# A change to a kernel

A Trainium2 kernel in raw Bass. Each change is traced through the code before it is run; then its result is given, and at the end why.

## The inputs

From the reference program:

~~~python
kernel_name = 'mk_flamingo_gated_d4_seqx_r8_90d912'
~~~

The reference program's inputs, by name, type and shape:

~~~text
x: float32 [8, 256, 128]
ctx_1024: float32 [8, 256, 128]
mask_Bx1xSxS2_ik1: int32 [8, 1, 256, 256]
mask_BxS2_bk0: bool [8, 256]
g_xattn: float32 [4]
g_ffn: float32 [4]
L0_xattn_adj: float32 [256, 256]
L0_xattn_Wq: float32 [128, 128]
L0_xattn_bq: float32 [128]
L0_xattn_Wk: float32 [128, 128]
L0_xattn_bk: float32 [128]
L0_xattn_Wv: float32 [128, 128]
L0_xattn_bv: float32 [128]
L0_xattn_Wo: float32 [128, 128]
L0_xattn_bo: float32 [128]
L0_ffn_tile_sigs: float32 [8, 128]
L0_ffn_W: float32 [8, 128, 128]
L0_ffn_b: float32 [8, 128]
L1_xattn_Wq: float32 [128, 128]
L1_xattn_Wk: float32 [128, 128]
L1_xattn_Wv: float32 [128, 128]
L1_xattn_Wo: float32 [128, 128]
L1_xattn_q_norm_w: float32 [8]
L1_xattn_k_norm_w: float32 [8]
L1_ffn_wi: float32 [512, 128]
L1_ffn_bi: float32 [512]
L1_ffn_wo: float32 [128, 512]
L1_ffn_bo: float32 [128]
L1_ffn_lora_A: float32 [8, 16, 128]
L1_ffn_lora_B: float32 [8, 512, 16]
L1_ffn_gate_w: float32 [8, 128]
L1_ffn_gate_b: float32 [8]
L2_xattn_rms_scale: float32 [128]
L2_xattn_q_w: float32 [4, 128, 32]
L2_xattn_kv_w: float32 [2, 1, 128, 32]
L2_xattn_out_w: float32 [4, 32, 128]
L2_ffn_Wr: float32 [8, 128]
L2_ffn_W1: float32 [8, 128, 512]
L2_ffn_b1: float32 [8, 512]
L2_ffn_Wo: float32 [512, 128]
L2_ffn_bo: float32 [128]
L2_ffn_gamma: float32 [128]
L2_ffn_beta: float32 [128]
L3_xattn_Wq: float32 [128, 128]
L3_xattn_bq: float32 [128]
L3_xattn_Wk: float32 [128, 128]
L3_xattn_bk: float32 [128]
L3_xattn_Wv: float32 [128, 128]
L3_xattn_bv: float32 [128]
L3_xattn_Wo: float32 [128, 128]
L3_xattn_bo: float32 [128]
L3_ffn_scores: float32 [512, 8]
L3_ffn_expert_weights: float32 [512, 2]
L3_ffn_top_experts: int32 [512, 2]
L3_ffn_w1: float32 [128, 1024]
L3_ffn_w2: float32 [1024, 128]
~~~

## The kernel

This version passes the check below. Parts that the changes do not touch are left out, as marked.

~~~python
from contextlib import ExitStack
import concourse.bass as bass
from concourse import mybir
F32 = mybir.dt.float32
BF16 = mybir.dt.bfloat16
I32 = mybir.dt.int32
U32 = mybir.dt.uint32
U8 = mybir.dt.uint8
ALU = mybir.AluOpType
ACT = mybir.ActivationFunctionType
AX = mybir.AxisListType
P = 128
BATCH = 8
SEQ = 256
NT = SEQ // P
ROWS = 4
HEADS = 16
HD = P // HEADS
MQ, MD = 4, 32
E = 8
RANK = 16
FF = 512
FT = FF // P
FF3 = 1024
FT3 = FF3 // P
STK = 64
TERMS = 6
KD = TERMS * HD
NEG = -1.0e30
FILL = -2.3819763e+38
SUBLAYERS = 8
TAIL_ROWS = 2
GROUP = 8
STACKS, WIDES, PROBS, BANKS = 3, 2, 4, 7
COLS = 32
LANES = P // COLS
EARLY = 4 + 2 * LANES
SETS = HEADS // LANES
def columns(parts):
    at, out = 0, {}
    for name, n in parts:
        out[name] = (at, n)
        at += n
    return out, at
PACKS = {
# ... lines 46 to 59 left out
SMALL = [("bf0", P), ("b1_f2", FF), ("part", 3)]
PICKS = [("sel", E * P), ("pick1", P), ("pick2", P)]
SPREADS = [("o", P // 2), ("r", P // 2), ("o2", P // 2), ("r2", P // 2)]
LATE_PACKS = ["c1", "c2", "c3", "c4"]
WHERE = {}
WIDTH = {}
# ... lines 66 to 68 left out
SMALL_COLS, SMALL_W = columns(SMALL)
PICK_COLS, PICK_W = columns(PICKS)
SPREAD_COLS, SPREAD_W = columns(SPREADS)
def row_steps(row):
    def keys(l):
        if l > 3:
            return [[]] * 5
        wide = l != 2
        return [[("kv", l, row)], [("k_turn", l, row)] if l == 1 else [], [("k_mid", l, row)] if wide else [],
                [("k_low", l, row)] if wide else [], [("k_flip", l, row, g) for g in range(2 if wide else 1)]]
# ... lines 79 to 105 left out
AHEAD = 2
COST = {"load": [("SP", .1), ("PE", .4), ("ACT", .27), ("DVE", 1.55), ("POOL", .7)], "mask": [("SP", .1)], "fetch": [("SP", .2)],
        "fold": [("ACT", .4), ("DVE", 3.1), ("PE", 0), ("POOL", 0)],
        "bias": [("POOL", 3.95), ("PE", .95), ("ACT", .48)],
        "kv": [("PE", 1), ("DVE", .66), ("ACT", .74)], ("kv", 1): [("PE", 1), ("DVE", 3.04), ("POOL", 5.5)],
        ("kv", 2): [("PE", .5), ("DVE", 2.2)],
        "k_turn": [("DVE", .34), ("ACT", .74)], "k_mid": [("DVE", .34), ("ACT", .52)], "k_low": [("DVE", .34)],
        "k_flip": [("PE", .6), ("ACT", .92)], ("k_flip", 2): [("PE", .42), ("ACT", .26)],
        "stats": [("DVE", 1.17), ("POOL", .68)], ("stats", 2): [("DVE", 1.17), ("POOL", 2.6)], "plus": [("POOL", .7)],
        "norm": [("DVE", .51)], "flip": [("PE", .42), ("ACT", .27)],
        "query": [("PE", .55), ("DVE", .45), ("ACT", .74)], ("query", 1): [("PE", .55), ("DVE", 2.66), ("POOL", 5.4)],
        ("query", 2): [("PE", .55), ("DVE", 2.84)],
        "q_turn": [("DVE", .34), ("ACT", .74)], "q_mid": [("DVE", .34), ("ACT", .52)], "q_low": [("DVE", .34)],
        "q_flip": [("PE", .6), ("ACT", .92)], ("q_flip", 2): [("PE", 1.5), ("ACT", .97)],
        "max": [("PE", .5), ("DVE", 1.13)], ("max", 0): [("PE", .85), ("DVE", 1.13)], ("max", 1): [("PE", .75), ("DVE", .87)],
        ("max", 2): [("PE", 2.3), ("DVE", 1.13)],
        "shift": [("DVE", .59)], ("shift", 2): [("DVE", .1)], "shift_flip": [("PE", .4), ("ACT", .28), ("SP", .3)],
        "attend": [("PE", .4), ("ACT", .92)], ("attend", 0): [("PE", .4), ("DVE", 1.13), ("ACT", 1.13)],
        ("attend", 1): [("PE", .35), ("ACT", .71), ("POOL", .6)], ("attend", 2): [("PE", 1.7), ("ACT", .92)],
        "weigh": [("PE", 1.03)], ("weigh", 1): [("PE", .82)], ("weigh", 2): [("PE", 1.9)], "divide": [("ACT", .49)],
        "o_flip": [("PE", 1.03), ("DVE", 2.13)], ("o_flip", 2): [("DVE", 2.13)], "mix": [("PE", .5), ("DVE", .4)],
        "route": [("PE", .55), ("DVE", 1.67)], ("route", 1): [("PE", .45), ("DVE", .5), ("ACT", .15)], "gate": [("DVE", 2.6)],
# ... lines 128 to 134 left out
PLACING = 0.45
LANDS = {"load": 4, "mask": 4, "fetch": 4, "shift_flip": 3.4, "store": 2}
HOP = {"PE": .32, "DVE": .14, "ACT": .16, "POOL": .12, "SP": .1}
BEGINS, CONSTS = 18, 36
ENGINES = ["PE", "DVE", "ACT", "POOL", "SP"]
def phases(s):
    own = COST.get(s[:2], COST[s[0]])
    if s[0] == "attend" and s[1] != 2 and s[3] == 0:
        own = [(e, us + PLACING) if e == "ACT" else (e, us) for e, us in own]
    return own
def starts_after(s, eng):
    kind, l, row = s[:3]
    part = s[3] if len(s) > 3 else None
    own = [e for e, _ in phases(s)]
    i = own.index(eng)
    def of(kind, l, *p):
        return (kind, l, row, *p)
# ... lines 152 to 163 left out
    if eng == "PE":
        last = 1 if l != 2 else 0
        out += {"kv": [(of("load", 0), "ACT")],
                "k_flip": [(of("kv", 2), "DVE") if l == 2 else (of("k_low", l), "DVE")],
                "flip": [(of("norm", l), "DVE")],
                "query": [(of("flip", l), "ACT")],
                "q_flip": [(of("query", 2), "DVE") if l == 2 else (of("q_low", l), "DVE")],
                "max": [(of("q_flip", l, last), "ACT"), (of("k_flip", l, last), "ACT")] + ([(of("bias", 0), "POOL")] if l == 0 else []),
                "shift_flip": [(of("shift", l), "DVE")],
                "attend": [(of("shift_flip", l), "SP")],
                "weigh": [(of("attend", l, 2 * (part or 0) + n), "POOL" if l == 1 else "ACT") for n in range(2)],
# ... lines 175 to 205 left out
    kind, l, row = s[:3]
# ... lines 207 to 222 left out
def psum_uses(s):
    kind, l = s[:2]
    at = s[1:]
    uses = {
# ... lines 227 to 229 left out
        "k_flip": [("kT_ps", "one", "kT")],
        "flip": [("xT_ps", "one", "xT")],
        "query": [("q_ps", "one", "q_in")],
        "q_flip": [("qT_ps", "one" if l != 2 else "two", "qT")],
        "max": [("max_ps", "two", "max")],
        "shift_flip": [("shift_ps", "one", "shiftT")],
        "attend": [("scores_ps", "two", "biased" if l == 0 else "probs")],
# ... lines 237 to 248 left out
def signals(s, eng):
# ... lines 250 to 271 left out
                "inner": ["h0"], "again": ["h1"], "deep": ["ht"]}[kind]
    if eng == "POOL":
        return {"fold": [], "load": ["ctx_rms"], "bias": ["bias", "bias_hi"], "kv": ["k_rms"], "query": ["q_rms"],
                "stats": ["rstd"] + (["rms"] if l == 2 else []), "plus": ["x_bias"], "attend": ["masked"],
                "again": ["h_sum"], "lift": ["y_res"], "outer": ["y_rstd"]}[kind]
    return []
class Plan:
    def __init__(self, rings):
        self.rings = rings
        self.orders = {e: [] for e in ENGINES}
        self.home, self.freed_by, self.value = {}, {}, {}
        self.place()
        count = {}
        for eng, order in self.orders.items():
            for s in order:
                for stage in signals(s, eng):
                    count[stage] = count.get(stage, 0) + 1
                    self.value[(stage, *s[1:])] = count[stage]
        self.names = sorted(count)
# ... lines 291 to 307 left out
        at = {n: 0 for n in queues}
# ... lines 309 to 386 left out
        self.time = max(ended.values())
def build(nc, dram, out):
    plan = Plan({"one": BANKS, "probs": PROBS, "wide": WIDES, "stack": STACKS, "turn": 1})
    with ExitStack() as ctx:
        def sb(name, shape, dt=F32):
            return ctx.enter_context(nc.sbuf_tensor(name, shape, dt))
        def each(name, shape, dt=F32):
            return [sb(f"{name}_row{b}", shape, dt) for b in range(ROWS)]
# ... lines 395 to 398 left out
        def W(name):
            n, a, w = WHERE[name]
            return pack[n][:, a:a + w]
        def biases(name):
            a, w = SMALL_COLS[name]
            return small_parts[:, a:a + w]
# ... lines 405 to 432 left out
        qT = each("qT", [P, 8, SEQ], BF16)
        kT = each("kT", [P, 8, SEQ], BF16)
        v = each("v", [P, NT, P])
        mrow8 = each("mrow8", [MD + 1, SEQ], U8)
        cst = each("cst", [P, NT, 6])
        cmv = each("cmv", [P, NT, 2])
        crms = each("crms", [P, NT])
        st = each("st", [P, NT, 6])
        mv = each("mv", [P, NT, 2])
        rstd = each("rstd", [P, NT])
        rms = each("rms", [P, NT])
# ... lines 444 to 448 left out
        k2 = each("k2", [P, NT, MD])
        v2 = each("v2", [P, NT, MD])
        nm2 = each("nm2", [P, NT, MQ])
        mT2 = each("mT2", [8, P])
# ... lines 453 to 467 left out
        q2 = [t[:, :, :].rearrange("p t (h d) -> p t h d", h=MQ) for t in brief]
        uT = [t[:, :, :].rearrange("p t d -> p (t d)") for t in qf]
        um = biasT
        weighed_sb = biasT
        q2T = [t[0:MD + 2, :, :].rearrange("p j q -> p (j q)").bitcast(F32).rearrange("p (h q) -> p h q", h=MQ) for t in qT]
        k2T = [t[0:MD + 2, 0:2, :].rearrange("p j q -> p (j q)").bitcast(F32) for t in kT]
        stacks = [sb(f"stack{i}", [P, NT * HEADS, 8, HD], BF16) for i in range(STACKS)]
        wides = [sb(f"wide{i}", [P, E, SEQ]) for i in range(WIDES)]
        probs = [sb(f"probs{i}", [P, 2, 512]) for i in range(PROBS)]
        vpad = sb("vpad", [P, NT, HEADS, COLS])
        ones = sb("ones", [P, COLS])
        picks = probs[0][0:16, :, :].rearrange("p r n -> p (r n)"), probs[1][0:16, :, :].rearrange("p r n -> p (r n)")
        small, rest = (t[0:3 * E, :, :].rearrange("p r n -> p (r n)") for t in (probs[2], probs[1]))
        banks = ctx.enter_context(nc.psum_tensor("banks", [P, BANKS * 512], F32))
        pv = ctx.enter_context(nc.psum_tensor("pv", [P, 512], F32))
        const_in = ctx.enter_context(nc.semaphore("const_in"))
        late_in = ctx.enter_context(nc.semaphore("late_in"))
        early_in = ctx.enter_context(nc.semaphore("early_in"))
        setup_zero = ctx.enter_context(nc.semaphore("setup_zero"))
        setup_act = ctx.enter_context(nc.semaphore("setup_act"))
        setup_dve = ctx.enter_context(nc.semaphore("setup_dve"))
        setup_pool = ctx.enter_context(nc.semaphore("setup_pool"))
        sem = {}
        for name in plan.names:
            sem[name] = ctx.enter_context(nc.semaphore(name))
        for b in range(ROWS):
            for name in ("x_in", "ctx_in", "mask_in", "row_in", "shift_in", "stored"):
                sem[name, b] = ctx.enter_context(nc.semaphore(f"{name}{b}"))
        sem["dve"] = ctx.enter_context(nc.semaphore("dve_done"))
        sem["act"] = ctx.enter_context(nc.semaphore("act_done"))
        sem["pool"] = ctx.enter_context(nc.semaphore("pool_done"))
        class Chain:
            def __init__(self, eng, s):
                self.eng, self.s, self.n = eng, s, 0
            def mark(self, ins):
                ins.then_inc(self.s, 1)
                self.n += 1
            def link(self, ins):
                self.mark(ins)
                self.eng.wait_ge(self.s, self.n)
        def shift_at(row, l):
            per = [16 * (2 if n == 2 else 4) for n in range(4)]
            return row // ROWS * sum(per) + sum(per[:l + 1])
        def x_from(s):
            kind, l, row = s[:3]
            if kind == "stats" and l == 0:
                return None
            if kind == "store":
                return ("x_fed", 3, row) if row < TAIL_ROWS else ("x_mixed", 3, row)
            return ("x_mixed", l - 4, row) if l >= 4 else ("x_fed", l - 1, row)
        def turn_before(l, row):
            ended = [t for t in plan.orders["ACT"] if t[0] == "divide"]
            i = ended.index(("divide", l, row))
            return ("sums", *ended[i - 1][1:]) if i else None
        with nc.Block() as block:
            @block.sync
            def _(sp):
                sp.dma_start(pack["c0"][:, :], dram["c0"]).then_inc(early_in, 16)
                sp.dma_start(picks[0], dram["picks"][:, 0:E * P]).then_inc(early_in, 16)
                sp.dma_start(picks[1][:, 0:2 * P], dram["picks"][:, E * P:PICK_W]).then_inc(early_in, 16)
                sp.dma_start(small[:, 0:SMALL_W], dram["small"]).then_inc(early_in, 16)
                sp.wait_ge(setup_zero, 1)
                for j in range(2):
                    for c in range(LANES):
                        row, head = COLS * c + j * (HD + 1), LANES * j + c
                        sp.dma_start(spreads[row:row + HD + 1, :], dram["spreads"][head * (HD + 1):(head + 1) * (HD + 1), 0:P]).then_inc(early_in, 16)
            @block.scalar
            def _(act):
                act.wait_ge(early_in, 16 * EARLY)
                act.activation(tg[:, :], W("g"), ACT.Tanh).then_inc(setup_act, 1)
                act.activation(wq0s[:, :], W("wq0"), ACT.Copy, scale=HD ** -0.5)
                act.activation(bq0s[:, :], W("bq0"), ACT.Copy, scale=HD ** -0.5)
                act.activation(selb[:, :], picks[0][0:E, :], ACT.Copy)
                act.activation(pickb[:, :], picks[1][:, 0:2 * P], ACT.Copy)
                for n in LATE_PACKS:
                    act.dma_start(pack[n][:, :], dram[n]).then_inc(const_in, 16)
                for i in range(2):
                    act.dma_start(late[i][:, :], dram["late"][:, i * FF3:(i + 1) * FF3]).then_inc(late_in, 16)
# ... lines 546 to 564 left out
                nc.vector.tensor_copy(identb[:, :], W("ident"))
# ... lines 566 to 585 left out
        def programs(block):
            def at(stage, s):
                return plan.value[(stage, *s[1:])]
            def bank(use, s):
                ring, i = plan.home[(use, *s[1:])]
                return banks[:, i * 512:(i + (2 if ring == "two" else 1)) * 512]
            def claim(eng, use, s):
                for stage in plan.freed_by[(use, *s[1:])]:
                    eng.wait_ge(sem[stage[0]], plan.value[stage])
            def came(row):
                return 16 * (row // ROWS + 1)
            def heads(t):
                return t[:, :, :].rearrange("p t (h d) -> p (t h) d", d=HD)
            def rope_products(ch, n, f, r, t2, ss):
                H2 = HD // 2
                V = nc.vector
                f4, r4, t4 = (t[:, :, :].rearrange("p t (h d) -> p t h d", d=HD) for t in (f, r, t2))
                ch.link(V.tensor_tensor(heads(r), heads(f), heads(f), ALU.mult))
                ch.link(V.tensor_reduce(ss[:, :], heads(r), AX.X, ALU.add))
                V.tensor_scalar(ss[:, :], ss[:, :], 1.0 / HD, 1e-10, ALU.mult, ALU.add).then_inc(sem[f"{n}_var"], 1)
                ch.mark(V.tensor_tensor(r4, f4, wc[n][:, :, None, :].to_broadcast([P, NT, HEADS, HD]), ALU.mult))
                ch.mark(V.tensor_tensor(t4[:, :, :, 0:H2], f4[:, :, :, H2:HD], ws[n][:, :, None, 0:H2].to_broadcast([P, NT, HEADS, H2]), ALU.mult))
                ch.link(V.tensor_tensor(t4[:, :, :, H2:HD], f4[:, :, :, 0:H2], ws[n][:, :, None, H2:HD].to_broadcast([P, NT, HEADS, H2]), ALU.mult))
                V.tensor_tensor(r[:, :, :], r[:, :, :], t2[:, :, :], ALU.add).then_inc(sem[f"{n}_prod"], 1)
            def parts(src, stack, lo, hi):
                return nc.scalar.activation(stack[:, :, lo:hi, :], heads(src)[:, :, None, :].to_broadcast([P, NT * HEADS, hi - lo, HD]), ACT.Copy)
            def stack_transposes(pe, ps, src, g):
                dst = ps[:, :].bitcast(BF16)
                for jj in range(4):
                    for t in range(NT):
                        hh = t * HEADS + 2 * (4 * g + jj)
                        ins = pe.transpose(dst[:, jj * SEQ + t * P:jj * SEQ + (t + 1) * P],
                                           src[:, hh:hh + 2, :, :].rearrange("p h g d -> p (h g d)"), identb[:, :])
                return ins
            def held(ring, use, s):
                return ring[plan.home[(use, *s[1:])][1]]
            def half_turn(dve, ch, f, tmp, dst, cname, sname, nh):
                c = W(cname).rearrange("p (t d) -> p t d", t=NT)
                sn = W(sname).rearrange("p (t d) -> p t d", t=NT)
                H2 = MD // 2
                V = nc.vector
                shape = [P, NT, nh, H2]
                ch.mark(V.tensor_tensor(dst, f, c[:, :, None, :].to_broadcast([P, NT, nh, MD]), ALU.mult))
                ch.mark(V.tensor_tensor(tmp[:, :, :, 0:H2], f[:, :, :, H2:MD], sn[:, :, None, 0:H2].to_broadcast(shape), ALU.mult))
                ch.link(V.tensor_tensor(tmp[:, :, :, H2:MD], f[:, :, :, 0:H2], sn[:, :, None, H2:MD].to_broadcast(shape), ALU.mult))
                return V.tensor_tensor(dst, dst, tmp, ALU.add)
            @block.sync
            def _(sp):
                for s in plan.orders["SP"]:
                    kind, l, row = s[:3]
                    b = row % ROWS
                    if kind == "load":
                        if row >= ROWS:
                            done = ("flip", 7 if row - ROWS < TAIL_ROWS else 3, row - ROWS)
                            sp.wait_ge(sem["xT_ps"], at("xT_ps", done))
                        sp.dma_start(cx[b][:, :, :], dram["ctx"][row].rearrange("(t p) d -> p t d", p=P)).then_inc(sem["ctx_in", b], 16)
                    if kind == "mask":
                        msk = held(wides, "mask", s)[:, 0:NT, :].bitcast(I32)
                        claim(sp, "mask", s)
                        sp.dma_start(msk, dram["mask"][row].rearrange("(t p) k -> p t k", p=P)).then_inc(sem["mask_in", b], 16)
                    if kind == "fetch":
                        if row >= ROWS:
                            sp.wait_ge(sem["stored", b], came(row - ROWS))
                        sp.dma_start(x[b][:, :, :], dram["x"][row].rearrange("(t p) d -> p t d", p=P)).then_inc(sem["x_in", b], 16)
                        sp.dma_start(mrow8[b][MD:MD + 1, :], dram["mrow"][row:row + 1]).then_inc(sem["row_in", b], 16)
                    if kind == "shift_flip":
                        sp.wait_ge(sem["shiftT"], at("shiftT", s))
                        if l == 2:
                            for t in range(NT):
                                sp.dma_start(q2T[b][MD + 1:MD + 2, :, t * P:(t + 1) * P], mT2[b][MQ * t:MQ * t + MQ, :]).then_inc(sem["shift_in", b], 16)
                        else:
                            for r in range(2):
                                for part in range(2):
                                    at_row = STK * r + KD + part
                                    n = 16 * r + 8 * part
                                    sp.dma_start(qT[b][at_row:at_row + 1, :, :], mT[b][n:n + 8, :]).then_inc(sem["shift_in", b], 16)
                    if kind == "store":
                        stage, *of = x_from(s)
# ... lines 664 to 668 left out
            def _(pool):
                ch = Chain(pool, sem["pool"])
                def power(t, n):
                    return pool.tensor_tensor(t, t, neghalf[:, 0:n], ALU.pow)
                for s in plan.orders["POOL"]:
# ... lines 674 to 684 left out
                        pool.tensor_tensor(bias, bias, adj, ALU.add).then_inc(sem["bias"], 1)
                        pool.wait_ge(sem["bias"], at("bias", s))
# ... lines 687 to 693 left out
                    if kind == "stats":
                        pool.wait_ge(sem["var"], at("var", s))
                        power(rstd[b][:, :], NT).then_inc(sem["rstd"], 1)
                        if l == 2:
                            pool.wait_ge(sem["rstd"], at("rstd", s))
                            ch.link(pool.tensor_tensor(rms[b][:, :], rstd[b][:, :], rstd[b][:, :], ALU.mult))
                            ch.link(pool.tensor_tensor(rms[b][:, :], rms[b][:, :], mv[b][:, :, 1], ALU.mult))
                            ch.link(pool.tensor_scalar(rms[b][:, :], rms[b][:, :], 1e-6, 0.0, ALU.add, ALU.add))
                            ch.link(power(rms[b][:, :], NT))
                            pool.tensor_tensor(rstd[b][:, :], rms[b][:, :], rstd[b][:, :], ALU.mult).then_inc(sem["rms"], 1)
                    if kind == "plus":
                        pool.wait_ge(sem["var"], at("var", s))
                        add = {0: tbo[0], 3: tbo[3], 6: tbeta}.get(l)
                        src = add if add is not None else tbeta
                        pool.tensor_tensor(xb[b][:, :, :], x[b][:, :, :], src[:, None, :].to_broadcast([P, NT, P]), ALU.add).then_inc(sem["x_bias"], 1)
                    if kind == "query" and l == 1:
                        pool.wait_ge(sem["q_var"], at("q_var", s))
# ... lines 711 to 714 left out
                        pool.affine_select(diag, diag, [[0, 2], [0, NT], [1, P]], ALU.is_ge, 0.0, base=0, channel_multiplier=-1).then_inc(sem["masked"], 1)
# ... lines 716 to 727 left out
            def _(act):
                for s in plan.orders["ACT"]:
                    kind, l, row = s[:3]
                    b = row % ROWS
                    def evac(dst, use, cols, stage, **kw):
                        act.wait_ge(sem[use], at(use, s))
                        act.activation(dst, cols, ACT.Copy, **kw).then_inc(sem[stage], 1)
# ... lines 735 to 738 left out
                        act.activation(rms1[:, :], W("rms"), ACT.Copy, bias=1.0).then_inc(sem["folded_act"], 1)
# ... lines 740 to 760 left out
                        src = bank("kT_ps", s)[:, :].bitcast(BF16).rearrange("p (j k) -> p j k", j=4)
                        evac(kT[b][:, 4 * g:4 * g + 4, :], "kT_ps", src, "kT")
                    if kind == "k_flip" and l == 2:
                        evac(k2T[b][0:MD, :], "kT_ps", bank("kT_ps", s)[0:MD, 0:SEQ], "kT")
                    if kind == "flip":
                        evac(xT[b][:, :], "xT_ps", bank("xT_ps", s)[:, 0:SEQ], "xT")
                    if kind == "q_flip" and l != 2:
                        g = s[3]
                        src = bank("qT_ps", s)[:, :].bitcast(BF16).rearrange("p (j k) -> p j k", j=4)
                        evac(qT[b][:, 4 * g:4 * g + 4, :], "qT_ps", src, "qT")
                    if kind == "q_flip" and l == 2:
                        src = bank("qT_ps", s)[0:MD, :].rearrange("p (h q) -> p h q", h=MQ)
                        act.wait_ge(sem["qT_ps"], at("qT_ps", s))
                        act.activation(q2T[b][0:MD, 0:2, :], src[:, 0:2, :], ACT.Copy)
                        act.activation(q2T[b][0:MD, 2:4, :], src[:, 2:4, :], ACT.Copy).then_inc(sem["qT"], 1)
                    if kind == "shift_flip":
                        if l == 2:
                            evac(mT2[b][:, :], "shift_ps", bank("shift_ps", s)[0:8, 0:P], "shiftT")
                        else:
                            evac(mT[b][:, :], "shift_ps", bank("shift_ps", s)[0:32, 0:P].bitcast(BF16), "shiftT")
                    if kind == "attend":
                        if s[3] == 0 and l != 2:
                            act.wait_ge(sem["v"], at("v", ("kv", l, row)))
                            ended = turn_before(l, row)
                            if ended:
# ... lines 786 to 838 left out
            def _(pe):
                ident = W("ident")
                def mm(dst, lhsT, rhs, start=True, stop=True, **kw):
                    return pe.matmul(dst, lhsT, rhs, start=start, stop=stop, **kw)
                for s in plan.orders["PE"]:
# ... lines 844 to 856 left out
                        pe.wait_ge(sem["bias"], at("bias", s))
# ... lines 858 to 878 left out
                    if kind == "k_flip":
                        if l == 2:
                            pe.wait_ge(sem["k_rot"], at("k_rot", low))
                            claim(pe, "kT_ps", s)
                            for t in range(NT):
                                ins = pe.transpose(bank("kT_ps", s)[0:MD, t * P:(t + 1) * P], k2[b][:, t, :], ident)
                            ins.then_inc(sem["kT_ps"], 1)
                        else:
                            pe.wait_ge(sem["k_stack"], at("k_stack", low))
                            claim(pe, "kT_ps", s)
                            stack_transposes(pe, bank("kT_ps", s), held(stacks, "ks", low), s[3]).then_inc(sem["kT_ps"], 1)
                    if kind == "flip":
                        pe.wait_ge(sem["x_normed"], at("x_normed", s))
# ... lines 892 to 903 left out
                    if kind == "q_flip":
                        pe.wait_ge(sem["q_stack"], at("q_stack", low))
                        if l == 2:
                            claim(pe, "qT_ps", s)
                            for hh in range(MQ):
                                for t in range(NT):
                                    ins = pe.transpose(bank("qT_ps", s)[0:MD, hh * SEQ + t * P:hh * SEQ + (t + 1) * P],
                                                       q2[b][:, t, hh, :], ident)
                            ins.then_inc(sem["qT_ps"], 1)
                        else:
                            claim(pe, "qT_ps", s)
                            stack_transposes(pe, bank("qT_ps", s), held(stacks, "qs", low), s[3]).then_inc(sem["qT_ps"], 1)
                    if kind == "max":
                        part = s[3]
                        if part == 0:
                            last = 1 if l != 2 else 0
                            pe.wait_ge(sem["qT"], at("qT", ("q_flip", l, row, last)))
                            pe.wait_ge(sem["kT"], at("kT", ("k_flip", l, row, last)))
                            if l == 2:
                                pe.wait_ge(sem["mask_row"], at("mask_row", ("kv", l, row)))
                            if l == 0:
                                pe.wait_ge(sem["bias_hi"], at("bias_hi", ("bias", 0, row)))
                        claim(pe, "max_ps", s)
                        ps = bank("max_ps", s)[:, :].rearrange("p (i h k) -> p i h k", i=2, h=2)
                        if l == 2:
                            for h in range(MQ):
                                ins = mm(ps[:, h // 2, h % 2, :], q2T[b][0:MD + 1, h, part * P:(part + 1) * P], k2T[b][0:MD + 1, :])
                        else:
                            t, jp = part // 4, part % 4
                            kn = P if l == 1 and t == 0 else SEQ
# ... lines 934 to 956 left out
                    if kind == "attend":
                        part = s[3]
                        if part == 0:
                            pe.wait_ge(sem["shift_in", b], shift_at(row, l))
                        claim(pe, "scores_ps", s)
                        ps = bank("scores_ps", s)
                        for r in range(2):
                            for k in range(NT):
                                if l == 2:
                                    ins = mm(ps[:, r * 512 + k * SEQ:r * 512 + (k + 1) * SEQ], k2T[b][:, k * P:(k + 1) * P],
                                             q2T[b][:, 2 * part + r, :])
                                    continue
                                rows = slice(STK * r, STK * r + KD + 2)
                                q0 = P if l == 1 and k == 1 else 0
# ... lines 971 to 974 left out
                    if kind == "weigh":
# ... lines 976 to 990 left out
                        for k in range(NT):
                            q0 = P if l == 1 and k == 1 else 0
                            for c in range(LANES):
                                rows = slice(COLS * c, COLS * (c + 1))
                                rhs = pr[c // 2][:, c % 2, k * SEQ:k * SEQ + SEQ - q0]
                                if l == 2:
                                    mm(pv[rows, 0:SEQ], v2[b][:, k, :], rhs, start=(k == 0), stop=(k == NT - 1), skip_group_check=True)
                                else:
                                    ins = mm(pv[rows, g * SEQ + q0:(g + 1) * SEQ], vpad[:, k, LANES * part + c, :], rhs,
                                             start=(j == 0 and k == 0), stop=(j == 1 and k == NT - 1), skip_group_check=True)
                            for c in range(LANES if l == 2 else 0):
                                rows = slice(COLS * c, COLS * (c + 1))
                                ins = mm(pv[rows, SEQ:2 * SEQ], ones[:, :], pr[c // 2][:, c % 2, k * SEQ:(k + 1) * SEQ],
                                         start=False, stop=(k == NT - 1), skip_group_check=True)
                        ins.then_inc(sem["weighed"], 1)
                    if kind == "o_flip" and l != 2:
# ... lines 1007 to 1117 left out
            def _(dve):
                ch = Chain(dve, sem["dve"])
                V = nc.vector
                def half(ap):
                    return ap.rearrange("p (t d) -> p t d", t=NT)
                def layer_stats(src, b, m, sums):
                    for t in range(NT):
                        ch.link(V.bn_stats(sums[b][:, t, :], src[:, t, :]))
                    for t in range(NT):
                        ch.link(V.bn_aggr(m[b][:, t, :], sums[b][:, t, :]))
                for s in plan.orders["DVE"]:
# ... lines 1129 to 1158 left out
                    if kind == "kv":
                        dve.wait_ge(sem["kv_ps"], at("kv_ps", s))
                        ps = bank("kv_ps", s)
                        if l == 2:
# ... lines 1163 to 1173 left out
                            ins.then_inc(sem["k_in"], 1)
                            dve.wait_ge(sem["k_in"], at("k_in", s))
                            half_turn(dve, ch, kk[:, :, None, :], kr[b][:, :, 0:MD].unsqueeze(2), k2[b][:, :, None, :], "ck2", "sk2", 1).then_inc(sem["k_rot"], 1)
                            dve.wait_ge(sem["row_in", b], came(row))
                            ch.link(V.memset(k2T[b][MD:MD + 2, :], 1.0))
                            V.tensor_scalar(k2T[b][MD:MD + 1, :], mrow8[b][MD:MD + 1, :], 0.0, FILL, ALU.is_equal, ALU.mult).then_inc(sem["mask_row"], 1)
                        else:
                            vin = half(ps[:, SEQ:2 * SEQ])
                            vd = v[b]
# ... lines 1183 to 1197 left out
                        V.tensor_scalar(rstd[b][:, :], mv[b][:, :, 1], 1e-5, None, ALU.add).then_inc(sem["var"], 1)
                    if kind == "norm":
                        n = "rms" if l == 2 else "rstd"
                        dve.wait_ge(sem[n], at(n, ("stats", l, row)))
# ... lines 1202 to 1206 left out
                    if kind == "query":
# ... lines 1208 to 1218 left out
                        if l == 2:
                            q4 = qf[b][:, :, :].rearrange("p t (h d) -> p t h d", d=MD)
                            r4 = qr[b][:, :, :].rearrange("p t (h d) -> p t h d", d=MD)
                            ch.mark(V.memset(q2T[b][MD:MD + 2, :, :], 1.0))
                            half_turn(dve, ch, q4, r4, q2[b], "cq2", "sq2", MQ).then_inc(sem["q_stack"], 1)
                    for n in "kq" if l != 2 else "":
                        f, r, ss = qf, qr, {"k": kss, "q": qss}[n]
# ... lines 1226 to 1283 left out
                        dve.wait_ge(sem["x_bias"], at("x_bias", ("stats", l, row)))
# ... lines 1285 to 1340 left out
                        dve.wait_ge(sem["x_bias"], at("x_bias", ("stats", 4 + l, row)))
# ... lines 1342 to 1369 left out
                        dve.wait_ge(sem["x_bias"], at("x_bias", ("stats", 7, row)))
# ... lines 1371 to 1379 left out
def kernel(**inputs):
# ... lines 1381 to 1386 left out
    def rows(n):
        return np.broadcast_to(a[n].reshape(1, -1), (P, a[n].size))
    def tiles(w):
        return w.reshape(-1, P, w.shape[-1]).transpose(1, 0, 2).reshape(P, -1)
    pos = np.arange(SEQ, dtype=f)
    def spread(t):
        return tiles(np.ascontiguousarray(t.astype(f)))
# ... lines 1394 to 1441 left out
    arrays |= {"small": np.concatenate([np.tile(a["L0_ffn_b"], (3, 1)), np.tile(a["L2_ffn_b1"], (3, 1)), np.repeat(np.eye(3, dtype=f), E, 0)], axis=1), "spreads": spreads,
# ... lines 1443 to 1447 left out
    dram = {n: nc.dram_tensor(f"in_{n}", v.shape, _mybir.dt.from_np(v.dtype), kind="ExternalInput").ap() for n, v in arrays.items()}
    out = nc.dram_tensor("out", (BATCH, SEQ, P), _mybir.dt.float32, kind="ExternalOutput").ap()
# ... lines 1450 to 1453 left out
~~~

## The check

Each version is built for the chip and then run in the instruction-level simulator with its race detector on. The run must end, and the outputs must be finite and agree with the reference within bounds. A version can fail by a data race, a semaphore race, a deadlock, NaN or inf, wrong values, a read of memory that it has not written, or a refusal by the build. The simulator fills memory that was never written with NaN and refuses most reads of bytes that still belong to an earlier tile. The race detector takes semaphore waits and drains, with what follows from them, as order. Queue order serves between TensorE's matmuls and transposes, except in the row-tile case below; on another engine it does not order a compute instruction's write after an earlier compute instruction's read, whatever the distance. It also counts as data races, when nothing orders them, two engines on one PSUM bank and 32-partition quadrant, reads included; two matmuls from different row tiles of one tiling mode into one bank and quadrant; and two Pool instructions in which different Q7 cores both read or both write the same 16 partitions, the cores being counted from each operand's start partition. A wait on an engine's compute instruction covers its earlier compute instructions. Most reads of SBUF or PSUM bytes last written under another tensor's name are refused, padding included.

## Change 1, to the kernel above

~~~diff
--- before.py
+++ after.py
@@ -108,20 +108,20 @@
         "fold": [("ACT", .4), ("DVE", 3.1), ("PE", 0), ("POOL", 0)],
         "bias": [("POOL", 3.95), ("PE", .95), ("ACT", .48)],
         "kv": [("PE", 1), ("DVE", .66), ("ACT", .74)], ("kv", 1): [("PE", 1), ("DVE", 3.04), ("POOL", 5.5)],
-        ("kv", 2): [("PE", .5), ("DVE", 2.2)],
+        ("kv", 2): [("PE", .5), ("DVE", 2.5)],
         "k_turn": [("DVE", .34), ("ACT", .74)], "k_mid": [("DVE", .34), ("ACT", .52)], "k_low": [("DVE", .34)],
-        "k_flip": [("PE", .6), ("ACT", .92)], ("k_flip", 2): [("PE", .42), ("ACT", .26)],
-        "stats": [("DVE", 1.17), ("POOL", .68)], ("stats", 2): [("DVE", 1.17), ("POOL", 2.6)], "plus": [("POOL", .7)],
+        "k_flip": [("PE", .6), ("ACT", .92)], ("k_flip", 2): [("PE", .7), ("ACT", .55)],
+        "stats": [("DVE", 1.17), ("POOL", .68)], ("stats", 2): [("DVE", 1.17), ("POOL", 2.6)], "plus": [("POOL", .7)], ("plus", 2): [("POOL", 2)],
         "norm": [("DVE", .51)], "flip": [("PE", .42), ("ACT", .27)],
         "query": [("PE", .55), ("DVE", .45), ("ACT", .74)], ("query", 1): [("PE", .55), ("DVE", 2.66), ("POOL", 5.4)],
-        ("query", 2): [("PE", .55), ("DVE", 2.84)],
+        ("query", 2): [("PE", .55), ("DVE", 1.9)],
         "q_turn": [("DVE", .34), ("ACT", .74)], "q_mid": [("DVE", .34), ("ACT", .52)], "q_low": [("DVE", .34)],
-        "q_flip": [("PE", .6), ("ACT", .92)], ("q_flip", 2): [("PE", 1.5), ("ACT", .97)],
+        "q_flip": [("PE", .6), ("ACT", .92)], ("q_flip", 2): [("PE", 1.7), ("ACT", .97)],
         "max": [("PE", .5), ("DVE", 1.13)], ("max", 0): [("PE", .85), ("DVE", 1.13)], ("max", 1): [("PE", .75), ("DVE", .87)],
-        ("max", 2): [("PE", 2.3), ("DVE", 1.13)],
+        ("max", 2): [("PE", 1.2), ("DVE", 1.13)],
         "shift": [("DVE", .59)], ("shift", 2): [("DVE", .1)], "shift_flip": [("PE", .4), ("ACT", .28), ("SP", .3)],
         "attend": [("PE", .4), ("ACT", .92)], ("attend", 0): [("PE", .4), ("DVE", 1.13), ("ACT", 1.13)],
-        ("attend", 1): [("PE", .35), ("ACT", .71), ("POOL", .6)], ("attend", 2): [("PE", 1.7), ("ACT", .92)],
+        ("attend", 1): [("PE", .35), ("ACT", .71), ("POOL", .6)], ("attend", 2): [("PE", .9), ("ACT", .92)],
         "weigh": [("PE", 1.03)], ("weigh", 1): [("PE", .82)], ("weigh", 2): [("PE", 1.9)], "divide": [("ACT", .49)],
         "o_flip": [("PE", 1.03), ("DVE", 2.13)], ("o_flip", 2): [("DVE", 2.13)], "mix": [("PE", .5), ("DVE", .4)],
         "route": [("PE", .55), ("DVE", 1.67)], ("route", 1): [("PE", .45), ("DVE", .5), ("ACT", .15)], "gate": [("DVE", 2.6)],
@@ -168,7 +168,7 @@
                 "flip": [(of("norm", l), "DVE")],
                 "query": [(of("flip", l), "ACT")],
                 "q_flip": [(of("query", 2), "DVE") if l == 2 else (of("q_low", l), "DVE")],
-                "max": [(of("q_flip", l, last), "ACT"), (of("k_flip", l, last), "ACT")] + ([(of("bias", 0), "POOL")] if l == 0 else []),
+                "max": [(of("q_flip", l, last), "ACT"), (of("k_flip", l, last), "ACT")] + ([(of("bias", 0), "POOL")] if l == 0 else [(of("plus", 2), "POOL")] if l == 2 else []),
                 "shift_flip": [(of("shift", l), "DVE")],
                 "attend": [(of("shift_flip", l), "SP")],
                 "weigh": [(of("attend", l, 2 * (part or 0) + n), "POOL" if l == 1 else "ACT") for n in range(2)],
@@ -230,7 +230,7 @@
         "k_flip": [("kT_ps", "one", "kT")],
         "flip": [("xT_ps", "one", "xT")],
         "query": [("q_ps", "one", "q_in")],
-        "q_flip": [("qT_ps", "one" if l != 2 else "two", "qT")],
+        "q_flip": [("qT_ps", "one", "qT")],
         "max": [("max_ps", "two", "max")],
         "shift_flip": [("shift_ps", "one", "shiftT")],
         "attend": [("scores_ps", "two", "biased" if l == 0 else "probs")],
@@ -272,7 +272,7 @@
                 "inner": ["h0"], "again": ["h1"], "deep": ["ht"]}[kind]
     if eng == "POOL":
         return {"fold": [], "load": ["ctx_rms"], "bias": ["bias", "bias_hi"], "kv": ["k_rms"], "query": ["q_rms"],
-                "stats": ["rstd"] + (["rms"] if l == 2 else []), "plus": ["x_bias"], "attend": ["masked"],
+                "stats": ["rstd"] + (["rms"] if l == 2 else []), "plus": (["q_ones"] if l == 2 else []) + ["x_bias"], "attend": ["masked"],
                 "again": ["h_sum"], "lift": ["y_res"], "outer": ["y_rstd"]}[kind]
     return []
 class Plan:
@@ -433,7 +433,7 @@
         qT = each("qT", [P, 8, SEQ], BF16)
         kT = each("kT", [P, 8, SEQ], BF16)
         v = each("v", [P, NT, P])
-        mrow8 = each("mrow8", [MD + 1, SEQ], U8)
+        mrow8 = each("mrow8", [P, SEQ], U8)
         cst = each("cst", [P, NT, 6])
         cmv = each("cmv", [P, NT, 2])
         crms = each("crms", [P, NT])
@@ -469,8 +469,8 @@
         uT = [t[:, :, :].rearrange("p t d -> p (t d)") for t in qf]
         um = biasT
         weighed_sb = biasT
-        q2T = [t[0:MD + 2, :, :].rearrange("p j q -> p (j q)").bitcast(F32).rearrange("p (h q) -> p h q", h=MQ) for t in qT]
-        k2T = [t[0:MD + 2, 0:2, :].rearrange("p j q -> p (j q)").bitcast(F32) for t in kT]
+        q2T = [t[:, 0:4, :].rearrange("p j q -> p (j q)").bitcast(F32).rearrange("p (h q) -> p h q", h=2) for t in qT]
+        k2T = [t[:, 0:2, :].rearrange("p j q -> p (j q)").bitcast(F32) for t in kT]
         stacks = [sb(f"stack{i}", [P, NT * HEADS, 8, HD], BF16) for i in range(STACKS)]
         wides = [sb(f"wide{i}", [P, E, SEQ]) for i in range(WIDES)]
         probs = [sb(f"probs{i}", [P, 2, 512]) for i in range(PROBS)]
@@ -506,8 +506,7 @@
                 self.mark(ins)
                 self.eng.wait_ge(self.s, self.n)
         def shift_at(row, l):
-            per = [16 * (2 if n == 2 else 4) for n in range(4)]
-            return row // ROWS * sum(per) + sum(per[:l + 1])
+            return 16 * 4 * (row // ROWS * 4 + l + 1)
         def x_from(s):
             kind, l, row = s[:3]
             if kind == "stats" and l == 0:
@@ -647,12 +646,15 @@
                         if row >= ROWS:
                             sp.wait_ge(sem["stored", b], came(row - ROWS))
                         sp.dma_start(x[b][:, :, :], dram["x"][row].rearrange("(t p) d -> p t d", p=P)).then_inc(sem["x_in", b], 16)
-                        sp.dma_start(mrow8[b][MD:MD + 1, :], dram["mrow"][row:row + 1]).then_inc(sem["row_in", b], 16)
+                        for r in range(2):
+                            sp.dma_start(mrow8[b][STK * r + MD:STK * r + MD + 1, :], dram["mrow"][row:row + 1]).then_inc(sem["row_in", b], 16)
                     if kind == "shift_flip":
                         sp.wait_ge(sem["shiftT"], at("shiftT", s))
                         if l == 2:
                             for t in range(NT):
-                                sp.dma_start(q2T[b][MD + 1:MD + 2, :, t * P:(t + 1) * P], mT2[b][MQ * t:MQ * t + MQ, :]).then_inc(sem["shift_in", b], 16)
+                                for r in range(2):
+                                    at_row, n = STK * r + MD + 1, MQ * t + 2 * r
+                                    sp.dma_start(q2T[b][at_row:at_row + 1, :, t * P:(t + 1) * P], mT2[b][n:n + 2, :]).then_inc(sem["shift_in", b], 16)
                         else:
                             for r in range(2):
                                 for part in range(2):
@@ -703,6 +705,11 @@
                             pool.tensor_tensor(rstd[b][:, :], rms[b][:, :], rstd[b][:, :], ALU.mult).then_inc(sem["rms"], 1)
                     if kind == "plus":
                         pool.wait_ge(sem["var"], at("var", s))
+                        if l == 2:
+                            pool.wait_ge(sem["rms"], at("rms", ("stats", l, row)))
+                            ch.link(pool.memset(q2T[b][MD:MD + 2, :, :], 1.0))
+                            pool.memset(q2T[b][STK + MD:STK + MD + 2, :, :], 1.0).then_inc(sem["q_ones"], 1)
+                            pool.wait_ge(sem["q_ones"], at("q_ones", s))
                         add = {0: tbo[0], 3: tbo[3], 6: tbeta}.get(l)
                         src = add if add is not None else tbeta
                         pool.tensor_tensor(xb[b][:, :, :], x[b][:, :, :], src[:, None, :].to_broadcast([P, NT, P]), ALU.add).then_inc(sem["x_bias"], 1)
@@ -761,7 +768,11 @@
                         src = bank("kT_ps", s)[:, :].bitcast(BF16).rearrange("p (j k) -> p j k", j=4)
                         evac(kT[b][:, 4 * g:4 * g + 4, :], "kT_ps", src, "kT")
                     if kind == "k_flip" and l == 2:
-                        evac(k2T[b][0:MD, :], "kT_ps", bank("kT_ps", s)[0:MD, 0:SEQ], "kT")
+                        act.wait_ge(sem["kT_ps"], at("kT_ps", s))
+                        for r in range(2):
+                            rows = slice(STK * r, STK * r + MD)
+                            ins = act.activation(k2T[b][rows, :], bank("kT_ps", s)[rows, 0:SEQ], ACT.Copy)
+                        ins.then_inc(sem["kT"], 1)
                     if kind == "flip":
                         evac(xT[b][:, :], "xT_ps", bank("xT_ps", s)[:, 0:SEQ], "xT")
                     if kind == "q_flip" and l != 2:
@@ -769,10 +780,12 @@
                         src = bank("qT_ps", s)[:, :].bitcast(BF16).rearrange("p (j k) -> p j k", j=4)
                         evac(qT[b][:, 4 * g:4 * g + 4, :], "qT_ps", src, "qT")
                     if kind == "q_flip" and l == 2:
-                        src = bank("qT_ps", s)[0:MD, :].rearrange("p (h q) -> p h q", h=MQ)
+                        src = bank("qT_ps", s)[:, :].rearrange("p (h q) -> p h q", h=2)
                         act.wait_ge(sem["qT_ps"], at("qT_ps", s))
-                        act.activation(q2T[b][0:MD, 0:2, :], src[:, 0:2, :], ACT.Copy)
-                        act.activation(q2T[b][0:MD, 2:4, :], src[:, 2:4, :], ACT.Copy).then_inc(sem["qT"], 1)
+                        for r in range(2):
+                            rows = slice(STK * r, STK * r + MD)
+                            ins = act.activation(q2T[b][rows, :, :], src[rows, :, :], ACT.Copy)
+                        ins.then_inc(sem["qT"], 1)
                     if kind == "shift_flip":
                         if l == 2:
                             evac(mT2[b][:, :], "shift_ps", bank("shift_ps", s)[0:8, 0:P], "shiftT")
@@ -881,7 +894,8 @@
                             pe.wait_ge(sem["k_rot"], at("k_rot", low))
                             claim(pe, "kT_ps", s)
                             for t in range(NT):
-                                ins = pe.transpose(bank("kT_ps", s)[0:MD, t * P:(t + 1) * P], k2[b][:, t, :], ident)
+                                pe.transpose(bank("kT_ps", s)[0:MD, t * P:(t + 1) * P], k2[b][:, t, :], ident)
+                                ins = mm(bank("kT_ps", s)[STK:STK + MD, t * P:(t + 1) * P], k2[b][:, t, :], ident)
                             ins.then_inc(sem["kT_ps"], 1)
                         else:
                             pe.wait_ge(sem["k_stack"], at("k_stack", low))
@@ -905,10 +919,11 @@
                         pe.wait_ge(sem["q_stack"], at("q_stack", low))
                         if l == 2:
                             claim(pe, "qT_ps", s)
-                            for hh in range(MQ):
+                            for hh in range(2):
                                 for t in range(NT):
-                                    ins = pe.transpose(bank("qT_ps", s)[0:MD, hh * SEQ + t * P:hh * SEQ + (t + 1) * P],
-                                                       q2[b][:, t, hh, :], ident)
+                                    cols = slice(hh * SEQ + t * P, hh * SEQ + (t + 1) * P)
+                                    pe.transpose(bank("qT_ps", s)[0:MD, cols], q2[b][:, t, hh, :], ident)
+                                    ins = mm(bank("qT_ps", s)[STK:STK + MD, cols], q2[b][:, t, 2 + hh, :], ident)
                             ins.then_inc(sem["qT_ps"], 1)
                         else:
                             claim(pe, "qT_ps", s)
@@ -921,13 +936,16 @@
                             pe.wait_ge(sem["kT"], at("kT", ("k_flip", l, row, last)))
                             if l == 2:
                                 pe.wait_ge(sem["mask_row"], at("mask_row", ("kv", l, row)))
+                                pe.wait_ge(sem["q_ones"], at("q_ones", ("plus", l, row)))
                             if l == 0:
                                 pe.wait_ge(sem["bias_hi"], at("bias_hi", ("bias", 0, row)))
                         claim(pe, "max_ps", s)
                         ps = bank("max_ps", s)[:, :].rearrange("p (i h k) -> p i h k", i=2, h=2)
                         if l == 2:
-                            for h in range(MQ):
-                                ins = mm(ps[:, h // 2, h % 2, :], q2T[b][0:MD + 1, h, part * P:(part + 1) * P], k2T[b][0:MD + 1, :])
+                            for hh in range(2):
+                                for r in range(2):
+                                    rows = slice(STK * r, STK * r + MD + 1)
+                                    ins = mm(ps[:, r, hh, :], q2T[b][rows, hh, part * P:(part + 1) * P], k2T[b][rows, :])
                         else:
                             t, jp = part // 4, part % 4
                             kn = P if l == 1 and t == 0 else SEQ
@@ -963,8 +981,9 @@
                         for r in range(2):
                             for k in range(NT):
                                 if l == 2:
-                                    ins = mm(ps[:, r * 512 + k * SEQ:r * 512 + (k + 1) * SEQ], k2T[b][:, k * P:(k + 1) * P],
-                                             q2T[b][:, 2 * part + r, :])
+                                    rows = slice(STK * r, STK * r + MD + 2)
+                                    ins = mm(ps[:, r * 512 + k * SEQ:r * 512 + (k + 1) * SEQ], k2T[b][rows, k * P:(k + 1) * P],
+                                             q2T[b][rows, part, :])
                                     continue
                                 rows = slice(STK * r, STK * r + KD + 2)
                                 q0 = P if l == 1 and k == 1 else 0
@@ -992,7 +1011,8 @@
                             q0 = P if l == 1 and k == 1 else 0
                             for c in range(LANES):
                                 rows = slice(COLS * c, COLS * (c + 1))
-                                rhs = pr[c // 2][:, c % 2, k * SEQ:k * SEQ + SEQ - q0]
+                                pair, r = (c % 2, c // 2) if l == 2 else (c // 2, c % 2)
+                                rhs = pr[pair][:, r, k * SEQ:k * SEQ + SEQ - q0]
                                 if l == 2:
                                     mm(pv[rows, 0:SEQ], v2[b][:, k, :], rhs, start=(k == 0), stop=(k == NT - 1), skip_group_check=True)
                                 else:
@@ -1000,7 +1020,7 @@
                                              start=(j == 0 and k == 0), stop=(j == 1 and k == NT - 1), skip_group_check=True)
                             for c in range(LANES if l == 2 else 0):
                                 rows = slice(COLS * c, COLS * (c + 1))
-                                ins = mm(pv[rows, SEQ:2 * SEQ], ones[:, :], pr[c // 2][:, c % 2, k * SEQ:(k + 1) * SEQ],
+                                ins = mm(pv[rows, SEQ:2 * SEQ], ones[:, :], pr[c % 2][:, c // 2, k * SEQ:(k + 1) * SEQ],
                                          start=False, stop=(k == NT - 1), skip_group_check=True)
                         ins.then_inc(sem["weighed"], 1)
                     if kind == "o_flip" and l != 2:
@@ -1174,9 +1194,16 @@
                             ins.then_inc(sem["k_in"], 1)
                             dve.wait_ge(sem["k_in"], at("k_in", s))
                             half_turn(dve, ch, kk[:, :, None, :], kr[b][:, :, 0:MD].unsqueeze(2), k2[b][:, :, None, :], "ck2", "sk2", 1).then_inc(sem["k_rot"], 1)
-                            dve.wait_ge(sem["row_in", b], came(row))
-                            ch.link(V.memset(k2T[b][MD:MD + 2, :], 1.0))
-                            V.tensor_scalar(k2T[b][MD:MD + 1, :], mrow8[b][MD:MD + 1, :], 0.0, FILL, ALU.is_equal, ALU.mult).then_inc(sem["mask_row"], 1)
+                            dve.wait_ge(sem["row_in", b], 2 * came(row))
+                            for r in range(2):
+                                ch.mark(V.memset(k2T[b][STK * r + MD:STK * r + MD + 2, :], 1.0))
+                            dve.wait_ge(sem["dve"], ch.n)
+                            for r in range(2):
+                                one = slice(STK * r + MD, STK * r + MD + 1)
+                                ins = V.tensor_scalar(k2T[b][one, :], mrow8[b][one, :], 0.0, FILL, ALU.is_equal, ALU.mult)
+                                if r == 0:
+                                    ch.mark(ins)
+                            ins.then_inc(sem["mask_row"], 1)
                         else:
                             vin = half(ps[:, SEQ:2 * SEQ])
                             vd = v[b]
@@ -1219,7 +1246,6 @@
                         if l == 2:
                             q4 = qf[b][:, :, :].rearrange("p t (h d) -> p t h d", d=MD)
                             r4 = qr[b][:, :, :].rearrange("p t (h d) -> p t h d", d=MD)
-                            ch.mark(V.memset(q2T[b][MD:MD + 2, :, :], 1.0))
                             half_turn(dve, ch, q4, r4, q2[b], "cq2", "sq2", MQ).then_inc(sem["q_stack"], 1)
                     for n in "kq" if l != 2 else "":
                         f, r, ss = qf, qr, {"k": kss, "q": qss}[n]
~~~

### Trace

**Step 1. Hunks in order.**
- `COST`: timings for `kv 2`, `k_flip 2`, `plus 2`, `query 2`, `q_flip 2`, `max 2`, `attend 2`; these steer the planned order.
- `starts_after`: `max` at l=2 also follows `plus 2` on POOL.
- `psum_uses`: `qT_ps` is always one bank.
- `signals`: `plus` at l=2 gives `q_ones`, then `x_bias`.
- `mrow8`: 33 partitions become 128.
- `q2T`, `k2T`: all partitions; `q2T` is [P, 2, 256].
- `shift_at`: 64 per layer.
- SP: two mask-row DMAs, four l=2 shift DMAs.
- POOL `plus`: two memsets on `q2T`.
- ACT: `k2T` and `q2T` evacuated in two row groups.
- PE: doubled `k_flip`, split `q_flip`, row-tiled `max` and `attend`, swapped indices in `weigh`.
- DVE: two-row-group mask in `kv`, memset removed from `query`.

**Step 2. Views.** `t[:, 0:4, :]` is 4·256 = 1024 bf16, or 512 fp32, giving [P, 2, 256]. `t[:, 0:2, :]` is 256 fp32. `mrow8` keeps 256 bytes per partition, so space does not grow. Names remain `qT` and `kT`, so bytes are read under the name that wrote them.

**Step 3. PSUM in q_flip.** Does one bank suffice? Columns are `hh * SEQ + t * P`: the first trip is 0:128, the second 128:256, the last 384:512. 512 fp32 is exactly 2 KiB. The transpose writes partitions 0:32 and `mm` writes 64:96. Both contract all 128 rows, so no pair of row tiles arises; the column positions differ. `start=True` clears bits over bank × written quadrant, as the Trainium skill's PSUM page says, and clears no data. Every output is a single finished matmul, so cleared bits cost nothing. `q2.T @ ident` reproduces the transpose. ACT reads only partitions 0:32 and 64:96, all written, after `qT_ps` from the last `mm`. `k_flip` has the same form on columns 0:256. That closes.

**Step 4. Heads in max.** Row group 0 of `q2T` holds heads hh = 0, 1; row group 1 holds heads `2 + hh`. `max` writes `ps[:, r, hh, :]`, so head 2r+hh lands at bank r, half hh. The old line put head h at `h // 2, h % 2`, the same place, so the unchanged DVE reduction sees the same order. Operands are rows 0:33 and 64:97, two row tiles. Do they share a bank? Bank r belongs to tile r alone, so no collision.

**Step 5. Heads in attend and weigh.** `attend` part p, r reads `q2T[b][rows, part, :]`, which is head 2r+p, and writes bank r. `weigh` for head c takes `pr[c % 2][:, c // 2]`. With c=0: part 0, r 0. With c=1: part 1, r 0. With c=2: part 0, r 1. With c=3: part 1, r 1. All match 2r+p, and the denominator matmul uses the same indices. `pv` rows stay in head order.

**Step 6. Shift row.** `mT2` row is `MQ * t + head`. The DMA takes n = 4t+2r and 2 rows: t=0,r=0 gives 0:2; t=0,r=1 gives 2:4; t=1,r=1 gives 6:8. The destination is row 33 or 97, [1, 2, 128]. Four DMAs give 64. `shift_at(0, 0)` = 64, `shift_at(0, 2)` = 192, `shift_at(4, 0)` = 320, after 256 from the first visit. The counts agree. `max` reads up to partitions 32 and 96 only, so the shift row is disjoint from it.

**Step 7. Mask row.** Each fetch adds two increments of 16; `2 * came(row)` is 32 then 64. DVE memsets 32:34 and 96:98 with marks, then waits `ch.n`, covering both before the overwrite of 32 and 96. The r=1 instruction increments `mask_row`; a wait on it covers r=0. Starts 32 and 96 suit DVE, and input and output share a quadrant.

**Step 8. Who writes the ones?** The removed DVE memset is replaced by POOL. `max` at part 0 waits `q_ones` at ("plus", 2, row). Partitions 32:34 and 96:98 are thus written before `max`, and the shift DMA overwrites 33 and 97 only after `shiftT`, which follows `max`. Does POOL overwrite layer 1's `qT` while PE still reads it? POOL waits `var` of stats 2, which reads x after layer 1 (`x_from`: `x_fed`, 1). That result needs layer 1's attention, so the PE reads are over. ACT's `q_flip` rows 0:32 and 64:96 do not overlap the memsets.

The first row-group-1 writes (64:96 of `kT` by ACT, 96:98 by DVE) face the same PE reads as rows 0:34: layer 1 matmuls read both row groups. The existing guard for `kv 2`, DVE's `kv_ps` wait, rests on a PE step order in lines left out, but it orders whole PE instructions, and both groups are issued in the same steps.

**Step 9. POOL neighbours.** The memset starts at partition 32, so its core 0 writes partitions that another core serves in instructions starting at 0. The Trainium skill's GPSIMD page says consecutive Pool instructions are no barrier between cores. After the first memset: `ch.link` waits. After the second: a wait on `q_ones` precedes the `xb` add. Before the first: `rms` of the same row, the last instruction of stats 2, is awaited, and that covers everything earlier. Could another row's POOL work stand between stats 2 and plus 2? For instance a `power` for `k_rms` would then be unawaited. The order comes from `place`, `row_steps` and `takes`, which are left out; the printed lines show no such step between. If plus 2 preceded stats 2, the `rms` wait would hang; that also rests on omitted lines. Neither is shown.

**Step 10. Plan consistency.** `signals` lists `q_ones` before `x_bias`, each incremented once per l=2 `plus`. `plan.names` creates the semaphore. `max` takes its new dependency into the plan, so PE is placed behind POOL. That `plus` exists at l=2 is suggested by the fallback `tbeta` for layers outside 0, 3, 6; `row_steps` is partly left out.

**Step 11. Weighing.** Heads, banks, counts and initial writes all agree. The riskiest new access is the POOL memset on `q2T[b][MD:MD + 2, :, :]`, closed towards its predecessors by `pool.wait_ge(sem["rms"], ...)` provided POOL runs plus directly after stats, and towards PE by the `q_ones` wait. The forecast is a pass, with a Pool-core race as the remaining danger.

Verdict before the run: it passes the check (chance of passing: 69 in 100).

### Result

The version passed the check. It also gave the right result on a Trainium2 chip.

## Why change 1 passed

A near version failed with a data race:

~~~text
RaceCondition: Serialization hazard (Pool instruction with Q7 core 2 writing SBUF partitions 32-47 then Pool instruction with Q7 core 0 writing SBUF partitions 32-47): the earlier instruction is Pool instruction #89 and engine Pool is only synchronized with Pool instructions through #88 when the current instruction issues; two Q7 cores both reading, or both writing, the same 16 SBUF partitions at the same time can corrupt data and hang the Pool engine (seen on trn2 hardware). Make the Pool engine wait for the earlier instruction's completion before it issues the current one.
Earlier instruction:
[cut]
~~~

From that version to this one:

~~~diff
--- before.py
+++ after.py
@@ -707,7 +707,8 @@
                         pool.wait_ge(sem["var"], at("var", s))
                         if l == 2:
-                            for r in range(2):
-                                ones_in = pool.memset(q2T[b][STK * r + MD:STK * r + MD + 2, :, :], 1.0)
-                            ones_in.then_inc(sem["q_ones"], 1)
+                            pool.wait_ge(sem["rms"], at("rms", ("stats", l, row)))
+                            ch.link(pool.memset(q2T[b][MD:MD + 2, :, :], 1.0))
+                            pool.memset(q2T[b][STK + MD:STK + MD + 2, :, :], 1.0).then_inc(sem["q_ones"], 1)
+                            pool.wait_ge(sem["q_ones"], at("q_ones", s))
                         add = {0: tbo[0], 3: tbo[3], 6: tbeta}.get(l)
                         src = add if add is not None else tbeta
~~~

The likeliest break was the new Pool memset `q2T[b][MD:MD + 2, :, :]`. By the check's rule, Q7 cores are counted from the operand's start partition. This memset starts at 32, so its core 0 writes in partitions 32-47, which core 2 serves in a Pool instruction starting at 0.

The near version put no wait on Pool's own earlier work before that memset. Its message names this hazard: core 2 writing 32-47, then core 0 writing 32-47, with Pool synchronised only through #88 when #89 was the earlier instruction. The later one is likely the r = 0 memset; #89 is likely the `rstd` multiply that increments `rms`, as the message is cut before naming it.

This version first runs `pool.wait_ge(sem["rms"], at("rms", ("stats", l, row)))`. By the check's rule that wait covers the awaited instruction and Pool's earlier ones. On the other side, `pool.wait_ge(sem["q_ones"], at("q_ones", s))` precedes the `xb` add, which starts at 0, so its cores 2 and 6 reach 32-47 and 96-111. A version lacking only that second wait is not run. PE's use of the ones is ordered by its own `q_ones` wait before `max`.

The trace in hindsight. The forecast was right. Step 9 decided it: it took the start-at-32 memset, saw that core 0 meets partitions another core serves, and closed the side before it with the `rms` wait and the side after it with the `q_ones` wait. Step 9's doubt about Pool work between stats and plus, step 10's existence of `plus` at l=2, and step 8's guard for `kv 2` rested on left-out lines; the pass settles them for this plan, showing neither the race nor the hang feared there. The separate report of a right result on a Trainium2 chip covers that run. The danger kept in step 11 is absent in the passing version.

To carry over. When a memset moved to Pool starts at a partition other than 0, count the Q7 cores from that start and look for a wait on Pool's own preceding instruction and another before its next one.
